# A change to a kernel

A Trainium2 kernel in raw Bass. Each change is traced through the code before it is run; then its result is given, and at the end why.

## The inputs

From the reference program:

~~~python
kernel_name = 'mk_decoder_preln_d1_seqx_r4_b667c4'
~~~

The reference program's inputs, by name, type and shape:

~~~text
x: float32 [4, 512, 256]
ctx_1024: float32 [4, 1601, 256]
L0_attn_Wz_f: float32 [256, 256]
L0_attn_bz_f: float32 [256]
L0_attn_Wh_f: float32 [256, 256]
L0_attn_bh_f: float32 [256]
L0_attn_Wz_b: float32 [256, 256]
L0_attn_bz_b: float32 [256]
L0_attn_Wh_b: float32 [256, 256]
L0_attn_bh_b: float32 [256]
L0_attn_W_out: float32 [512, 256]
L0_attn_b_out: float32 [256]
L0_xattn_Wq: float32 [256, 256]
L0_xattn_Wk: float32 [256, 256]
L0_xattn_Wv: float32 [256, 256]
L0_ffn_Wq: float32 [256, 512]
L0_ffn_bq: float32 [512]
L0_ffn_bn_gamma: float32 [64]
L0_ffn_bn_beta: float32 [64]
L0_ffn_sub_key0: float32 [32, 32]
L0_ffn_sub_key1: float32 [32, 32]
L0_ffn_expert_down: float32 [256, 256]
L0_ffn_expert_up: float32 [256, 256]
~~~

## The kernel

This version passes the check below. Parts that the changes do not touch are left out, as marked.

~~~python
import concourse.bass as bass
from concourse import mybir
from contextlib import ExitStack
F32 = mybir.dt.float32
F32R = mybir.dt.float32r
ALU = mybir.AluOpType
ACT = mybir.ActivationFunctionType
AX = mybir.AxisListType
P = 128
BATCH, SEQ, D = 4, 512, 256
TOKENS = BATCH * SEQ
TPB = SEQ // P
TILES = TOKENS // P
DC = D // P
CTX = 1601
CT = -(-CTX // P)
# ... lines 17 to 22 left out
HEADS, QD = 8, 64
HALF = QD // 2
KEYS, TOPK, EXPERTS = 32, 4, 256
QC = HEADS * QD // P
ATT_SCALE = float(D) ** -0.5
# ... lines 28 to 30 left out
    def sb(self, name, shape, dt=F32):
        return self.ctx.enter_context(self.nc.sbuf_tensor(f"{self.name}_{name}", shape, dt))
    def ps(self, name, shape, dt=F32):
        return self.ctx.enter_context(self.nc.psum_tensor(f"{self.name}_{name}", shape, dt))
    def sem(self, name):
        return self.ctx.enter_context(self.nc.semaphore(f"{self.name}_{name}"))
# ... lines 37 to 56 left out
        last = pe.matmul(out, ll, rh, start=False, stop=(i == n - 1))
    return last
def rstd_tail(dve, link, ve, root, y, t, u, rstd):
    link(dve.reciprocal(y, root))
    link(dve.tensor_tensor(t, y, y, ALU.mult))
    link(dve.scalar_tensor_tensor(out=u, in0=t, scalar=-0.5, in1=ve, op0=ALU.mult, op1=ALU.mult))
    return dve.scalar_tensor_tensor(out=rstd, in0=u, scalar=1.5, in1=y, op0=ALU.add, op1=ALU.mult)
def stage_gru(nc, keep, d):
    x_all, ident, mv2 = keep["x"], keep["ident"], keep["mv2"]
    Mh, Ml, WvTh, WvTl = keep["Mh"], keep["Ml"], keep["WvTh"], keep["WvTl"]
    q0h, q0l = keep["qT0"]
    with ExitStack() as ctx:
        st = Stage(nc, ctx, "gru")
        LEFT = keep["moments_left"]
        ZB = 3
# ... lines 72 to 83 left out
        ve, root, y0, t0, u0, rstd = (st.sb(n, [P, TILES]) for n in ("ve", "root", "y0", "t0", "u0", "rstd"))
# ... lines 85 to 89 left out
        hT = st.sb("hT", [P, 2, 2 * DC, SEQ])
        pT = st.ps("pT", [P, DC, SEQ])
        pP = st.ps("pP", [P, 4, SEQ])
        pO = st.ps("pO", [P, 2, 2, D])
# ... lines 94 to 100 left out
        ve_ready, root_ready, nbias_ready = st.sem("ve_ready"), st.sem("root_ready"), st.sem("nbias_ready")
# ... lines 102 to 104 left out
        proj_mm, gates, relu_ready, g_ready, zg_ready, h_ready = (
            st.sem(n) for n in ("proj_mm", "gates", "relu_ready", "g_ready", "zg_ready", "h_ready"))
        ve2_ready, x0_mm, x0_high, x0_low, q0_mm, q0_high = (
            st.sem(n) for n in ("ve2_ready", "x0_mm", "x0_high", "x0_low", "q0_mm", "q0_high"))
        xb_ready, out_mm, x2_ready = st.sem("xb_ready"), st.sem("out_mm"), st.sem("x2_ready")
# ... lines 110 to 112 left out
        FIRST = 6
        UNITS = 2 * DC
# ... lines 115 to 117 left out
        with nc.Block() as block:
# ... lines 119 to 163 left out
            def _(act):
# ... lines 165 to 189 left out
                for b in range(BATCH):
                    for u in range(UNITS):
                        n, way, ch = b * UNITS + u, u // DC, u % DC
                        for i in pieces_at(n):
                            act.wait_ge(ld_piece[i % RAW], 16 * (i // RAW + 1))
                            _, raw, hi, _ = pieces[i]
# ... lines 196 to 225 left out
            def _(dve):
                chained = [0]
                def link(ins):
                    chained[0] += 1
                    ins.then_inc(dve_chain, 1)
                    dve.wait_ge(dve_chain, chained[0])
# ... lines 232 to 282 left out
                def scan(b, u):
# ... lines 284 to 288 left out
                    keepg, add = c[:, n % ZB], z[:, n % ZB]
                    if u >= DC:
                        keepg, add = c[:, n % ZB, ::-1], z[:, n % ZB, ::-1]
# ... lines 292 to 356 left out
            def _(pe):
# ... lines 358 to 373 left out
                def output(b, t):
                    if t == 0:
                        pe.wait_ge(h_ready, UNITS * (b + 1))
                        if b >= 1:
                            pe.wait_ge(x2_ready, b)
                    for k in range(2 * DC):
                        last = pe.matmul(pO[:, t // 2, t % 2], hT[:, b % 2, k, t * P:(t + 1) * P], wout[:, k],
                                         start=(k == 0), stop=(k == 2 * DC - 1))
                    last.then_inc(out_mm, 1)
                def last_output(b):
                    def add(k, t):
# ... lines 385 to 441 left out
def stage_attention(nc, keep, d):
    x_all, ident, mv2, mv3 = keep["x"], keep["ident"], keep["mv2"], keep["mv3"]
# ... lines 444 to 446 left out
    KB = -(-CPAD // SEQ)
    RING = 3
    GROUPS = [range(i, min(i + 4, CT)) for i in range(0, CT, 4)]
# ... lines 450 to 479 left out
    with ExitStack() as ctx:
        st = Stage(nc, ctx, "att")
        ve, root, y0, t0, u0, rstd = (st.sb(n, [P, TILES]) for n in ("ve", "root", "y0", "t0", "u0", "rstd"))
# ... lines 483 to 495 left out
        pS = st.ps("pS", [P, KB * SEQ])
        pA = st.ps("pA", [P, SEQ])
        pR = st.ps("pR", [P, RING, SEQ])
        dve_chain, root_ready, ve_ready, xn_ready = (st.sem(n) for n in ("dve_chain", "root_ready", "ve_ready", "xn_ready"))
# ... lines 500 to 502 left out
        score_mm, max_ready, exp_ready, rinv_ready = (st.sem(n) for n in ("score_mm", "max_ready", "exp_ready", "rinv_ready"))
# ... lines 504 to 520 left out
        def half(it, which, n):
# ... lines 522 to 543 left out
        with nc.Block() as block:
            @block.sync
            def _(sp):
# ... lines 547 to 551 left out
            def _(pool):
                for m in (cTh[1], cTl[1]):
                    pool.memset(m[:, :, CTX:CPAD].bitcast(F32), 0.0).then_inc(pad_set, 1)
                for g in range(TILES):
                    for i in pieces_at(g):
                        pool.wait_ge(piece_hi, i + 1)
                        wait_context(pool, i)
                        _, raw, hi, lo = pieces[i]
                        pool.tensor_tensor(lo, raw(i % RAW), hi.bitcast(F32), ALU.subtract).then_inc(piece_lo, 1)
            @block.scalar
            def _(act):
# ... lines 563 to 577 left out
                def piece_high(i):
                    act.wait_ge(ld_piece[i % RAW], 16 * (i // RAW + 1))
                    wait_context(act, i)
                    _, raw, hi, _ = pieces[i]
                    act.activation(hi, raw(i % RAW), ACT.Copy).then_inc(piece_hi, 1)
                for g in range(TILES + 2):
                    if 0 <= g - 2 < TILES:
                        values(g - 2)
                    left = list(pieces_at(g)) if g < TILES else []
                    for it in SLOTS[g]:
                        if it[0] == "E":
# ... lines 589 to 592 left out
                            act.activation(prob[:, g % 2], pS[:, 0:CTX], ACT.Exp, bias=nmax[:, g % 2:g % 2 + 1],
                                           scale=ATT_SCALE, accum_out=rowsum[:, g % 2:g % 2 + 1]).then_inc(exp_ready, 1)
# ... lines 595 to 604 left out
            def _(dve):
                chained = [0]
                def note(ins):
                    ins.then_inc(dve_chain, 1)
                    chained[0] += 1
                    return chained[0]
                def link(ins):
                    dve.wait_ge(dve_chain, note(ins))
# ... lines 613 to 630 left out
                def output(g):
                    n = place[("O", g, 0)]
                    dve.wait_ge(bank_full, n + 1)
                    dve.tensor_tensor(x_all[:, g], pR[:, n % RING, 0:D], x_all[:, g], ALU.add).then_inc(bank_free, 1)
# ... lines 635 to 638 left out
                def row_max(g):
                    h = g % 2
                    for j in range(KB):
                        for it in lows(g, j):
                            low(it)
                        dve.wait_ge(score_mm, KB * g + j + 1)
# ... lines 645 to 650 left out
                    dve.tensor_scalar(nmax[:, h:h + 1], tmax[:, h:h + 1], -ATT_SCALE, None, ALU.mult).then_inc(max_ready, 1)
                left = range(keep["moments_left"] * TPB, TILES)
# ... lines 653 to 658 left out
                dve.tensor_scalar(ve[:, TPB:], mv2[:, TPB:, 1], LN_EPS, None, ALU.add).then_inc(ve_ready, 1)
                for g in range(TILES + 2):
# ... lines 661 to 675 left out
                    if g == 0:
                        dve.wait_ge(root_ready, 1)
# ... lines 678 to 680 left out
                    if g == TPB + 1:
                        dve.wait_ge(x3_ready, TPB)
                        dve.tensor_scalar(ve[:, 0:TPB], mv3[:, 0:TPB, 1], LN_EPS, None, ALU.add).then_inc(ve_ready, 1)
                    if g == TILES - 1:
                        dve.wait_ge(root_ready, 2)
# ... lines 686 to 688 left out
            def _(pe):
                def scores(g):
                    b, t = g // TPB, g % TPB
                    if b >= 1:
                        pe.wait_ge(bank_free, place[("Q", b, DC - 1)] + 1)
                    if b >= 1 and t == 0:
                        pe.wait_ge(piece_lo, PIECES * b)
                        pe.wait_ge(pad_set, 2)
                    if g >= 1:
                        pe.wait_ge(exp_ready, g)
                    for j in range(KB):
                        for it in between_scores(g, j):
                            item(it)
                        a, e = j * SEQ, min((j + 1) * SEQ, CPAD)
                        split_products(pe, pS[:, a:e], [
                            (tuple(q[:, k, t * P:(t + 1) * P] for q in qT[b % 2]),
                             (cTh[b % 2][:, k, a:e], cTl[b % 2][:, k, a:e])) for k in range(DC)]).then_inc(score_mm, 1)
                def item(it):
# ... lines 707 to 728 left out
                    elif kind == "Q":
                        pe.wait_ge(bank_free, place[("X", a, DC - 1)] + 1)
# ... lines 731 to 748 left out
                for g in range(TILES + 2):
                    if g < TILES:
                        scores(g)
                    for it in SLOTS[g]:
                        if it[0] not in "ES" and it not in early(g):
                            item(it)
def stage_ffn(nc, keep, d):
    x_all, ident, mv3 = keep["x"], keep["ident"], keep["mv3"]
    wqh, wql = keep["wqh"], keep["wql"]
# ... lines 758 to 766 stand in the diff
    QS = BATCH * QC
    ES = BATCH * DC
    with ExitStack() as ctx:
        st = Stage(nc, ctx, "ffn")
        down = st.sb("down", [P, DC, D])
        dnh, dnl = (st.sb(n, [P, DC, D], F32R) for n in ("dnh", "dnl"))
        up = st.sb("up", [P, DC, D])
        bq = st.sb("bq", [P, QC])
# ... lines 775 to 811 stand in the diff
        pK = pN = st.ps("pK", [P, SEQ])
        pB = st.ps("pB", [P, SEQ])
        def query_bank(n):
            return pO[:, n % 4] if n % 4 < 2 else pS[:, n % 4 - 2]
        def expert_bank(m):
            return pO[:, m % 4] if m % 4 < 2 else pT[:, m % 4 - 2]
        ld_down, ld_small, ld_key, ld_up = st.sem("ld_down"), st.sem("ld_small"), st.sem("ld_key"), st.sem("ld_up")
        zeroed, pair_ready, const_ready, dve_chain = (st.sem(n) for n in ("zeroed", "pair_ready", "const_ready", "dve_chain"))
        ve_ready, root_ready, down_high, down_low = (st.sem(n) for n in ("ve_ready", "root_ready", "down_high", "down_low"))
        keyn_ready, key_mm, key_ready = st.sem("keyn_ready"), st.sem("key_mm"), st.sem("key_ready")
        xn_ready, xT_mm, xTh_ready, xTl_ready = (st.sem(n) for n in ("xn_ready", "xT_mm", "xTh_ready", "xTl_ready"))
# ... lines 823 to 844 stand in the diff
            elif n < FIRST_ACT:
                eng.wait_ge(q_ready_pool, QC * (n - FIRST_POOL) + chunks)
            else:
                eng.wait_ge(q_ready_act, QC * (n - FIRST_ACT) + chunks)
# ... lines 849 to 857 stand in the diff
                sp.dma_start(bq[:], d["fbq"]).then_inc(ld_small, 16)
                sp.dma_start(affine[:], d["bn"]).then_inc(ld_small, 16)
                sp.dma_start(down[:], d["downT"].rearrange("(k p) n -> p k n", p=P)).then_inc(ld_down, 16)
# ... lines 861 to 868 stand in the diff
                    sp.wait_ge(y_ready, i + 1)
                    sp.dma_start(o[i], x_all[:, i]).then_inc(stored, 16)
                sp.wait_ge(stored, 16 * TILES)
# ... lines 872 to 902 stand in the diff
                    if i < LASTS:
                        outer(pool, i, 0, HEADS // 2).then_inc(prod_ready, 1)
                        pool.wait_ge(prod_ready, i + 1)
                        last = prod[:, i % PB, 0, EXPERTS - 1:EXPERTS]
# ... lines 907 to 919 stand in the diff
                        last = act.activation(xTs[b][0][:, k], pT[:, k], ACT.Copy)
                    last.then_inc(xTh_ready, 1)
                act.wait_ge(ld_small, 32)
                for b in range(BATCH):
                    for j in range(QC):
                        n = b * QC + j
                        act.wait_ge(query_mm, n + 1)
                        act.activation(qT[:, j, b * SEQ:(b + 1) * SEQ], query_bank(n), ACT.Identity,
                                       bias=bq[:, j:j + 1]).then_inc(query_read, 1)
# ... lines 929 to 940 stand in the diff
                        act.activation(q, q, ACT.Identity, scale=bn[:, 0:1], bias=bn[:, 1:2])\
                            .then_inc(q_ready_act, 1)
                def squared(n):
                    if n >= 1:
                        act.wait_ge(norm_mm, n)
                    for c in range(QC):
# ... lines 947 to 994 stand in the diff
                chained = [0]
                def note(ins):
                    ins.then_inc(dve_chain, 1)
                    chained[0] += 1
                    return chained[0]
                def need(count):
                    dve.wait_ge(dve_chain, count)
                def link(ins):
                    need(note(ins))
# ... lines 1004 to 1011 left out
                def low(b):
                    dve.wait_ge(xTh_ready, b)
                    for k in range(DC):
                        last = dve.tensor_tensor(xTs[b][1][:, k], pT[:, k], xTs[b][0][:, k].bitcast(F32), ALU.subtract)
# ... lines 1016 to 1022 stand in the diff
                link(dve.tensor_reduce(ku[:], keysq[:], AX.X, ALU.add))
                dve.tensor_scalar(k2[:], ku[:], NORM_EPS ** 2, None, ALU.max).then_inc(ve_ready, 1)
                for b in range(BATCH):
                    for j in range(QC):
                        n = b * QC + j
                        dve.wait_ge(query_read, n + 1)
                        last = dve.bn_stats(stats[:, n], qT[:, j, b * SEQ:(b + 1) * SEQ])
                        if j == 1 and b + 1 < BATCH:
                            low(b + 1)
# ... lines 1032 to 1040 stand in the diff
                    if b == 1:
                        dve.wait_ge(key_mm, 1)
                        dve.tensor_copy(keyT[:], pK[:, 0:P]).then_inc(key_ready, 1)
                link(last)
                dve.bn_aggr(mv[:], stats[:]).then_inc(mv_ready, 1)
                dve.wait_ge(avg_mm, 1)
                dve.tensor_scalar(avg[:, 1:2], pB[:, 1:2], BN_EPS, None, ALU.add)
# ... lines 1048 to 1056 stand in the diff
                def normed(n):
                    for c in range(QC):
                        q = qT[:, c, n * COLS:(n + 1) * COLS]
# ... lines 1060 to 1147 stand in the diff
                    dve.wait_ge(weight_mm, i - PB + 1)
                    a = note(outer(dve, i, 0, 1))
# ... lines 1150 to 1204 stand in the diff
                    pe.wait_ge(xn_ready, b)
                    if b >= 2:
# ... lines 1207 to 1212 left out
                def expert_product(m):
                    b, c = m // DC, m % DC
                    if m < 2:
                        pe.wait_ge(query_read, QS - 3 + m)
                    elif m < 4:
                        pe.wait_ge(xTl_ready, BATCH - 1)
                    else:
                        pe.wait_ge(gelu_ready, m - 3)
                    split_products(pe, expert_bank(m), [
                        ((dnh[:, k, c * P:(c + 1) * P], dnl[:, k, c * P:(c + 1) * P]), (xTs[b][0][:, k], xTs[b][1][:, k]))
                        for k in range(DC)]).then_inc(expert_mm, 1)
                def norms(n):
                    pe.wait_ge(sq_ready, n + 1)
                    if n >= 1:
                        pe.wait_ge(n2_ready, n)
                    for t in range(PER):
                        for c in range(QC):
                            a = t * HALVES + 4 * c
                            last = pe.matmul(pN[:, a:a + 4], sq[:, c, t * P:(t + 1) * P], group_of[:], start=True, stop=True)
                    last.then_inc(norm_mm, 1)
                def scores(i):
                    wait_query(pe, i // PER, QC)
                    if i >= 2:
                        pe.wait_ge(s_ready, i - 1)
                    for c in range(QC):
                        last = pe.matmul(pS[:, i % 2, c * P:(c + 1) * P], qT[:, c, i * P:(i + 1) * P], keyT[:],
                                         start=True, stop=True)
                    last.then_inc(score_mm, 1)
                def sum_heads(i):
# ... lines 1242 to 1262 stand in the diff
                        pe.wait_ge(xTl_ready, b)
                    for j in range(QC):
# ... lines 1265 to 1272 left out
                    if b == 1:
                        pe.wait_ge(keyn_ready, 1)
                        pe.transpose(pK[:, 0:P], keyn[:], ident[:]).then_inc(key_mm, 1)
# ... lines 1276 to 1280 left out
                for m in range(1, 3):
                    expert_product(m)
# ... lines 1283 to 1316 stand in the diff
        keep = {"x": st.sb("x", [P, TILES, D]), "ident": st.sb("ident", [P, P]), "mv2": st.sb("mv2", [P, TILES, 2]),
                "mv3": st.sb("mv3", [P, TILES, 2]), "moments_left": BATCH - 2}
        for n in ("Mh", "Ml", "WvTh", "WvTl"):
            keep[n] = st.sb(n, [P, DC, D], F32R)
# ... lines 1321 to 1363 left out
~~~

## The check

Each version is built for the chip and then run in the instruction-level simulator with its race detector on. The run must end, and the outputs must be finite and agree with the reference within bounds. A version can fail by a data race, a semaphore race, a deadlock, NaN or inf, wrong values, a read of memory that it has not written, or a refusal by the build. The simulator fills memory that was never written with NaN and refuses most reads of bytes that still belong to an earlier tile. The race detector takes semaphore waits and drains, with what follows from them, as order. Queue order serves between TensorE's matmuls and transposes, except in the row-tile case below; on another engine it does not order a compute instruction's write after an earlier compute instruction's read, whatever the distance. It also counts as data races, when nothing orders them, two engines on one PSUM bank and 32-partition quadrant, reads included; two matmuls from different row tiles of one tiling mode into one bank and quadrant; and two Pool instructions in which different Q7 cores both read or both write the same 16 partitions, the cores being counted from each operand's start partition. A wait on an engine's compute instruction covers its earlier compute instructions. Most reads of SBUF or PSUM bytes last written under another tensor's name are refused, padding included.

## Change 1, to the kernel above

~~~diff
--- before.py
+++ after.py
@@ -758,9 +758,11 @@
     PER = 2
     GROUPS = TILES // PER
     HALVES = 2 * HEADS
-    ROW = KEYS + TOPK
-    ABOVE = 8.0
+    PAD = TOPK
+    ROW = KEYS + PAD
+    ABOVE = 3.0e38
     FIRSTS = EXPERTS // KEYS
+    NEAR = KEYS + FIRSTS
     COLS = PER * P
     WEIGH, SUM = 5, 3
     PB = 3
@@ -775,37 +777,35 @@
         affine = st.sb("affine", [P, 2])
         key = st.sb("key", [P, P])
         keysq, keyn, keyT = st.sb("keysq", [P, P]), st.sb("keyn", [P, P]), st.sb("keyT", [P, P])
-        k2, kroot, ky, kt, ku, kinv = (st.sb(n, [P, 1]) for n in ("k2", "kroot", "ky", "kt", "ku", "kinv"))
+        k2, ku, kinv = (st.sb(n, [P, 1]) for n in ("k2", "ku", "kinv"))
         pair = st.sb("pair", [P, P])
         group_of = st.sb("group_of", [P, 4])
-        ve, root, y0, t0, u0, rstd = (st.sb(n, [P, TILES]) for n in ("ve", "root", "y0", "t0", "u0", "rstd"))
+        mhalf = st.sb("mhalf", [P, 1])
+        ve, rstd = (st.sb(n, [P, TILES]) for n in ("ve", "rstd"))
         xn = st.sb("xn", [P, 2, TPB, D])
         xTs = [keep["xT0"]] + [[st.sb(f"xT{b}{n}", [P, DC, SEQ], F32R) for n in "hl"] for b in range(1, BATCH)]
         qT = st.sb("qT", [P, QC, TOKENS])
         gT = st.sb("gT", [P, DC, TOKENS])
         stats = st.sb("stats", [P, QS, 6])
         mv, avg = st.sb("mv", [P, 2]), st.sb("avg", [P, 2])
-        nmean, diff, bve, broot, by, bt, bu, brstd = (
-            st.sb(n, [P, 1]) for n in ("nmean", "diff", "bve", "broot", "by", "bt", "bu", "brstd"))
+        nmean, diff, bve, brstd = (st.sb(n, [P, 1]) for n in ("nmean", "diff", "bve", "brstd"))
         bn = st.sb("bn", [P, 2])
         sq = st.sb("sq", [P, QC, COLS])
-        n2, nroot, ny, nt, nu, ninv = (st.sb(n, [P, 2, PER * HALVES]) for n in ("n2", "nroot", "ny", "nt", "nu", "ninv"))
-        s = st.sb("s", [P, 2, PER, HALVES, ROW])
-        picked = st.sb("picked", [P, PER, HALVES, ROW])
+        n2, ninv = (st.sb(n, [P, 2, PER * HALVES]) for n in ("n2", "ninv"))
+        s = st.sb("s", [P, 2, PER, HEADS, 2 * ROW])
+        picked = st.sb("picked", [P, PER, HEADS, 2 * ROW])
         top = st.sb("top", [P, 2, PER, HALVES, 2 * TOPK])
-        e = st.sb("e", [P, 2, PER, HALVES, KEYS])
-        etop = st.sb("etop", [P, 2, PER, HALVES, TOPK])
-        total = st.sb("total", [P, PER, HEADS, 2])
-        inv = st.sb("inv", [P, PER, HEADS, 2])
-        both = st.sb("both", [P, PER * HEADS])
-        raw1 = st.sb("raw1", [P, PER * HEADS, FIRSTS])
-        sum1, rest, restn = (st.sb(n, [P, PER, HEADS]) for n in ("sum1", "rest", "restn"))
+        ttop = st.sb("ttop", [P, 2, PER * HALVES, TOPK])
+        e = st.sb("e", [P, 2, PER, HEADS, NEAR])
+        total = st.sb("total", [P, PER * HEADS, 2])
+        inv = st.sb("inv", [P, PER * HEADS, 2])
+        near = st.sb("near", [P, 2, PER * HEADS, NEAR])
+        share = st.sb("share", [P, PER * HEADS, FIRSTS])
+        own = st.sb("own", [P, PER])
         first = st.sb("first", [P, 2, PER, HEADS, FIRSTS])
-        second = st.sb("second", [P, 2, PER, HEADS, KEYS])
         clamped = st.sb("clamped", [P, 2, PER])
         prod = st.sb("prod", [P, PB, HEADS, EXPERTS])
         hT = st.sb("hT", [P, 2, DC, P])
-        y = st.sb("y", [P, 2, D])
         pT = pW = st.ps("pT", [P, DC, SEQ])
         pO = st.ps("pO", [P, 2, SEQ])
         pS = st.ps("pS", [P, 2, SEQ])
@@ -823,22 +823,18 @@
         query_mm, query_read, expert_mm, gelu_ready = (
             st.sem(n) for n in ("query_mm", "query_read", "expert_mm", "gelu_ready"))
         mv_ready, avg_mm, bn_ready = st.sem("mv_ready"), st.sem("avg_mm"), st.sem("bn_ready")
-        sq_ready, norm_mm, n2_ready, nroot_ready = (
-            st.sem(n) for n in ("sq_ready", "norm_mm", "n2_ready", "nroot_ready"))
+        sq_ready, norm_mm, n2_ready, ninv_ready = (
+            st.sem(n) for n in ("sq_ready", "norm_mm", "n2_ready", "ninv_ready"))
         q_ready_dve, q_ready_pool, q_ready_act = (st.sem(n) for n in ("q_ready_dve", "q_ready_pool", "q_ready_act"))
-        score_mm, s_ready, top_ready, e_ready, etop_ready = (
-            st.sem(n) for n in ("score_mm", "s_ready", "top_ready", "e_ready", "etop_ready"))
-        weights_ready, prod_ready, prod_done, part_ready, weight_mm, h_ready, out_mm = (
-            st.sem(n) for n in ("weights_ready", "prod_ready", "prod_done", "part_ready", "weight_mm", "h_ready", "out_mm"))
-        out_read, y_ready, stored = st.sem("out_read"), st.sem("y_ready"), st.sem("stored")
-        ADD = WEIGH + 2
-        POOL_ADDS = TILES - WEIGH
+        score_mm, s_ready, scaled, top_ready, e_ready, ttop_ready, etop_ready, picked_ready = (
+            st.sem(n) for n in ("score_mm", "s_ready", "scaled", "top_ready", "e_ready", "ttop_ready", "etop_ready",
+                                "picked_ready"))
+        weights_ready, prod_ready, prod_done, weight_mm, h_ready, out_mm = (
+            st.sem(n) for n in ("weights_ready", "prod_ready", "prod_done", "weight_mm", "h_ready", "out_mm"))
+        y_ready, stored = st.sem("y_ready"), st.sem("stored")
         FIRST_POOL, FIRST_ACT = 2, 4
-        LEFT = TILES - WEIGH + 1
         LASTS = TILES - PER
         SHARE = 5
-        FOLDED = (4, 2)
-        FOLD_AT = (12, 13)
         def wait_query(eng, n, chunks):
             if n < FIRST_POOL:
                 eng.wait_ge(q_ready_dve, QC * n + chunks)
@@ -849,9 +845,10 @@
         def outer(eng, i, a, b):
             n, t = i // PER, i % PER
             shape = [P, b - a, FIRSTS, KEYS]
+            second = near[:, n % 2, t * HEADS + a:t * HEADS + b, 0:KEYS]
             return eng.tensor_tensor(prod[:, i % PB, a:b].rearrange("p h (i j) -> p h i j", j=KEYS),
                                      first[:, n % 2, t, a:b].unsqueeze(3).broadcast_to(shape),
-                                     second[:, n % 2, t, a:b].unsqueeze(2).broadcast_to(shape), ALU.mult)
+                                     second.unsqueeze(2).broadcast_to(shape), ALU.mult)
         with nc.Block() as block:
             @block.sync
             def _(sp):
@@ -861,8 +858,8 @@
                 sp.wait_ge(zeroed, 1)
                 for h in range(2):
                     for half in range(2):
-                        q = (2 * h + half) * HALF
-                        sp.dma_start(key[q:q + HALF, q:q + HALF], d["keys"][half]).then_inc(ld_key, 16)
+                        r, q = (2 * h + 1 - half) * HALF, (2 * h + half) * HALF
+                        sp.dma_start(key[r:r + HALF, q:q + HALF], d["keys"][half]).then_inc(ld_key, 16)
                 sp.dma_start(up[:], d["up"].rearrange("(c p) n -> p c n", p=P)).then_inc(ld_up, 16)
                 o = d["out"].rearrange("b (t p) d -> (b t) p d", p=P)
                 for i in range(TILES):
@@ -872,31 +869,51 @@
             @block.gpsimd
             def _(pool):
                 pool.memset(key[:], 0.0).then_inc(zeroed, 1)
+                pool.memset(mhalf[:], -0.5).then_inc(const_ready, 1)
+                def inverse_root(out, value):
+                    return pool.tensor_tensor(out, value, mhalf[:].broadcast_to([P, out.shape[1]]), ALU.pow)
+                pool.wait_ge(const_ready, 1)
+                pool.wait_ge(ve_ready, 1)
+                inverse_root(rstd[:, TPB:], ve[:, TPB:]).then_inc(root_ready, 1)
                 pool.memset(pair[:], 0.0).then_inc(pair_ready, 1)
                 pool.memset(group_of[:], 0.0).then_inc(const_ready, 1)
                 for n, off in enumerate((0, QD, -QD)):
                     pool.wait_ge(pair_ready, n + 1)
                     pool.affine_select(out=pair[:], in_=pair[:], compare_op=ALU.not_equal, fill=0.5, base=off,
                                        pattern=[[-1, P]], channel_multiplier=1).then_inc(pair_ready, 1)
-                pool.wait_ge(const_ready, 1)
+                pool.wait_ge(ve_ready, 2)
+                inverse_root(kinv[:], k2[:]).then_inc(root_ready, 1)
+                pool.wait_ge(root_ready, 2)
+                pool.wait_ge(const_ready, 2)
                 pool.wait_ge(pair_ready, 4)
                 for q in range(4):
-                    pool.memset(group_of[q * HALF:(q + 1) * HALF, q:q + 1], 1.0).then_inc(const_ready, 1)
-                pool.wait_ge(const_ready, 5)
-                pool.memset(s[:, :, :, :, KEYS:ROW], ABOVE).then_inc(const_ready, 1)
+                    pool.memset(group_of[q * HALF:(q + 1) * HALF, q ^ 1:(q ^ 1) + 1], 1.0).then_inc(const_ready, 1)
+                pool.wait_ge(const_ready, 6)
+                pool.memset(s[:, :, :, :, 0:PAD], ABOVE).then_inc(const_ready, 1)
+                pool.memset(s[:, :, :, :, 2 * ROW - PAD:], ABOVE).then_inc(const_ready, 1)
+                pool.wait_ge(ve_ready, 3)
+                inverse_root(brstd[:], bve[:]).then_inc(root_ready, 1)
                 pool.wait_ge(bn_ready, 1)
                 for n in range(FIRST_POOL, FIRST_ACT):
                     for c in range(QC):
                         q = qT[:, c, n * COLS:(n + 1) * COLS]
                         pool.tensor_scalar(q, q, bn[:, 0:1], bn[:, 1:2], ALU.mult, ALU.add).then_inc(q_ready_pool, 1)
-                def add_output(i):
-                    pool.wait_ge(out_read, i + 1)
-                    pool.tensor_tensor(x_all[:, i], y[:, i % 2], x_all[:, i], ALU.add).then_inc(y_ready, 1)
-                for i in range(TILES):
+                def inverse_norms(n):
+                    pool.wait_ge(n2_ready, n + 1)
+                    inverse_root(ninv[:, n % 2], n2[:, n % 2]).then_inc(ninv_ready, 1)
+                def scale(i):
                     n, t = i // PER, i % PER
-                    if t == 0:
-                        for j in range(max(i - ADD, 0), i - ADD + PER):
-                            add_output(j)
+                    pool.wait_ge(s_ready, i + 1)
+                    pool.wait_ge(ninv_ready, n + 1)
+                    if n >= 2:
+                        pool.wait_ge(weights_ready, n - 1)
+                    by = ninv[:, n % 2, t * HALVES:(t + 1) * HALVES].rearrange("p (h s) -> p h s", s=2)
+                    pool.tensor_tensor(e[:, n % 2, t, :, 0:KEYS], s[:, n % 2, t, :, PAD:ROW],
+                                       by[:, :, 0:1].broadcast_to([P, HEADS, KEYS]), ALU.mult)
+                    pool.tensor_tensor(e[:, n % 2, t, :, KEYS:NEAR], s[:, n % 2, t, :, ROW:ROW + FIRSTS],
+                                       by[:, :, 1:2].broadcast_to([P, HEADS, FIRSTS]), ALU.mult).then_inc(scaled, 1)
+                def products(i):
+                    n, t = i // PER, i % PER
                     pool.wait_ge(weights_ready, n + 1)
                     if i >= PB:
                         pool.wait_ge(weight_mm, i - PB + 1)
@@ -907,13 +924,20 @@
                         pool.tensor_tensor(last, last, clamped[:, n % 2, t:t + 1], ALU.add).then_inc(prod_done, 1)
                         outer(pool, i, HEADS // 2, HEADS).then_inc(prod_done, 1)
                     else:
-                        outer(pool, i, SHARE, HEADS).then_inc(part_ready, 1)
-                for i in range(TILES - ADD, POOL_ADDS):
-                    add_output(i)
+                        outer(pool, i, SHARE, HEADS).then_inc(prod_done, 1)
+                inverse_norms(0)
+                scale(0)
+                scale(1)
+                inverse_norms(1)
+                for n in range(GROUPS):
+                    for t in range(PER):
+                        if n + 1 < GROUPS:
+                            scale(PER * (n + 1) + t)
+                        products(PER * n + t)
+                    if n + 2 < GROUPS:
+                        inverse_norms(n + 2)
             @block.scalar
             def _(act):
-                act.wait_ge(ve_ready, 1)
-                act.activation(root[:, TPB:], ve[:, TPB:], ACT.Sqrt).then_inc(root_ready, 1)
                 def high(b):
                     act.wait_ge(xT_mm, b)
                     for k in range(DC):
@@ -929,12 +953,8 @@
                         if j == 1 and b + 1 < BATCH:
                             high(b + 1)
                     if b == 0:
-                        act.wait_ge(ve_ready, 2)
-                        act.activation(kroot[:], k2[:], ACT.Sqrt).then_inc(root_ready, 1)
                         act.wait_ge(ld_down, 16)
                         act.activation(dnh[:], down[:], ACT.Copy).then_inc(down_high, 1)
-                act.wait_ge(ve_ready, 3)
-                act.activation(broot[:], bve[:], ACT.Sqrt).then_inc(root_ready, 1)
                 def normed(n):
                     for c in range(QC):
                         q = qT[:, c, n * COLS:(n + 1) * COLS]
@@ -947,48 +967,51 @@
                         wait_query(act, n, c + 1)
                         last = act.activation(sq[:, c], qT[:, c, n * COLS:(n + 1) * COLS], ACT.Square)
                     last.then_inc(sq_ready, 1)
-                def norm_root(n):
-                    act.wait_ge(n2_ready, n + 1)
-                    act.activation(nroot[:, n % 2], n2[:, n % 2], ACT.Sqrt).then_inc(nroot_ready, 1)
+                def gelu(m):
+                    b, c = m // DC, m % DC
+                    act.wait_ge(expert_mm, m + 1)
+                    act.activation(gT[:, c, b * SEQ:(b + 1) * SEQ], expert_bank(m), ACT.Gelu).then_inc(gelu_ready, 1)
+                def take_scores(i):
+                    act.wait_ge(score_mm, i + 1)
+                    if i >= 2 * PER:
+                        act.wait_ge(picked_ready, i - 2 * PER + 1)
+                        act.wait_ge(scaled, i - 2 * PER + 1)
+                    act.activation(s[:, (i // PER) % 2, i % PER, :, PAD:2 * ROW - PAD],
+                                   pS[:, i % 2].rearrange("p (h k) -> p h k", k=2 * KEYS), ACT.Copy).then_inc(s_ready, 1)
                 def exponentials(i):
                     n, t = i // PER, i % PER
-                    act.wait_ge(s_ready, i + 1)
-                    if n >= 2:
-                        act.wait_ge(weights_ready, n - 1)
-                    act.activation(e[:, n % 2, t], s[:, n % 2, t, :, 0:KEYS], ACT.Exp).then_inc(e_ready, 1)
+                    act.wait_ge(scaled, i + 1)
+                    act.activation(e[:, n % 2, t], e[:, n % 2, t], ACT.Exp).then_inc(e_ready, 1)
+                def top_exponentials(n):
+                    act.wait_ge(ttop_ready, n + 1)
+                    act.activation(ttop[:, n % 2], ttop[:, n % 2], ACT.Exp).then_inc(etop_ready, 1)
                 def read_output(i):
                     act.wait_ge(out_mm, i + 1)
-                    if i >= 2:
-                        act.wait_ge(y_ready, i - 1)
-                    act.activation(y[:, i % 2], pO[:, i % 2, 0:D], ACT.Copy).then_inc(out_read, 1)
-                for n in range(2):
-                    squared(n)
-                    norm_root(n)
+                    act.activation(x_all[:, i], pO[:, i % 2, 0:D], ACT.Copy).then_inc(y_ready, 1)
+                for m in range(3):
+                    gelu(m)
+                take_scores(0)
+                take_scores(1)
+                squared(0)
+                squared(1)
+                for m in range(3, ES):
+                    gelu(m)
                 squared(2)
                 for n in range(GROUPS):
-                    if n >= 1 and n + 1 < GROUPS:
-                        if n + 1 >= FIRST_ACT:
-                            normed(n + 1)
-                        if n + 1 > 2:
-                            squared(n + 1)
                     for t in range(PER):
                         i = PER * n + t
+                        if 2 <= i + 1 < TILES:
+                            take_scores(i + 1)
                         exponentials(i)
-                        if t == 0 and i - WEIGH - 1 >= 0:
+                        if t == PER - 1:
+                            top_exponentials(n)
+                        if t == 0 and 3 <= n + 2 < GROUPS:
+                            if n + 2 >= FIRST_ACT:
+                                normed(n + 2)
+                            squared(n + 2)
+                        if i - WEIGH - 1 >= 0:
                             read_output(i - WEIGH - 1)
-                    act.wait_ge(top_ready, 2 * PER * (n + 1))
-                    act.activation(etop[:, n % 2], top[:, n % 2, :, :, TOPK:], ACT.Exp).then_inc(etop_ready, 1)
-                    if n >= 1 and n + 1 < GROUPS:
-                        norm_root(n + 1)
-                    if PER * n - WEIGH >= 0:
-                        read_output(PER * n - WEIGH)
-                    if n == 0:
-                        for m in range(ES):
-                            b, c = m // DC, m % DC
-                            act.wait_ge(expert_mm, m + 1)
-                            act.activation(gT[:, c, b * SEQ:(b + 1) * SEQ], expert_bank(m), ACT.Gelu)\
-                                .then_inc(gelu_ready, 1)
-                for i in range(TILES - WEIGH - 1, POOL_ADDS):
+                for i in range(TILES - WEIGH - 1, TILES):
                     read_output(i)
             @block.vector
             def _(dve):
@@ -1016,7 +1039,6 @@
                     last.then_inc(xTl_ready, 1)
                 dve.tensor_scalar(ve[:, TPB:], mv3[:, TPB:, 1], LN_EPS, None, ALU.add).then_inc(ve_ready, 1)
                 dve.wait_ge(root_ready, 1)
-                link(rstd_tail(dve, link, ve[:, TPB:], root[:, TPB:], y0[:, TPB:], t0[:, TPB:], u0[:, TPB:], rstd[:, TPB:]))
                 normalise(1)
                 dve.wait_ge(ld_key, 64)
                 link(dve.tensor_tensor(keysq[:], key[:], key[:], ALU.mult))
@@ -1032,9 +1054,7 @@
                             if b + 2 < BATCH:
                                 normalise(b + 2)
                     if b == 0:
-                        dve.wait_ge(ve_ready, 2)
                         dve.wait_ge(root_ready, 2)
-                        link(rstd_tail(dve, link, k2[:], kroot[:], ky[:], kt[:], ku[:], kinv[:]))
                         dve.tensor_scalar(keyn[:], key[:], kinv[:], None, ALU.mult).then_inc(keyn_ready, 1)
                         dve.wait_ge(down_high, 1)
                         dve.tensor_tensor(dnl[:], down[:], dnh[:].bitcast(F32), ALU.subtract).then_inc(down_low, 1)
@@ -1048,9 +1068,7 @@
                 dve.tensor_scalar(nmean[:], pB[:, 0:1], -1.0, None, ALU.mult)
                 link(dve.tensor_tensor(diff[:], mv[:, 0:1], pB[:, 0:1], ALU.subtract))
                 dve.tensor_scalar(bve[:], diff[:], diff[:], avg[:, 1:2], ALU.mult, ALU.add).then_inc(ve_ready, 1)
-                dve.wait_ge(ve_ready, 3)
                 dve.wait_ge(root_ready, 3)
-                link(rstd_tail(dve, link, bve[:], broot[:], by[:], bt[:], bu[:], brstd[:]))
                 link(dve.tensor_tensor(bn[:, 0:1], affine[:, 0:1], brstd[:], ALU.mult))
                 dve.tensor_scalar(bn[:, 1:2], bn[:, 0:1], nmean[:], affine[:, 1:2], ALU.mult, ALU.add).then_inc(bn_ready, 1)
                 dve.wait_ge(bn_ready, 1)
@@ -1060,88 +1078,64 @@
                         dve.tensor_scalar(q, q, bn[:, 0:1], bn[:, 1:2], ALU.mult, ALU.add).then_inc(q_ready_dve, 1)
                 def squares(n):
                     dve.wait_ge(norm_mm, n + 1)
+                    if n >= 2:
+                        dve.wait_ge(ninv_ready, n - 1)
                     dve.tensor_scalar(n2[:, n % 2], pN[:, 0:PER * HALVES], NORM_EPS ** 2, None, ALU.max)\
                         .then_inc(n2_ready, 1)
-                def inverse_norm_steps(n):
-                    h = n % 2
-                    yy, t, u = ny[:, h], nt[:, h], nu[:, h]
-                    dve.wait_ge(nroot_ready, n + 1)
-                    a = note(dve.reciprocal(yy, nroot[:, h]))
-                    yield
-                    need(a)
-                    a = note(dve.tensor_tensor(t, yy, yy, ALU.mult))
-                    yield
-                    need(a)
-                    a = note(dve.scalar_tensor_tensor(out=u, in0=t, scalar=-0.5, in1=n2[:, h], op0=ALU.mult,
-                                                      op1=ALU.mult))
-                    yield
-                    need(a)
-                    norms_at.append(note(dve.scalar_tensor_tensor(out=ninv[:, h], in0=u, scalar=1.5, in1=yy,
-                                                                  op0=ALU.add, op1=ALU.mult)))
-                    yield
                 def top_scores(i):
                     n, t = i // PER, i % PER
                     h = n % 2
-                    dve.wait_ge(score_mm, i + 1)
-                    need(norms_at[n])
-                    if n >= 2:
-                        dve.wait_ge(e_ready, PER * (n - 1))
-                    scale = ninv[:, h, t * HALVES:(t + 1) * HALVES].unsqueeze(2).broadcast_to([P, HALVES, KEYS])
-                    dve.tensor_tensor(s[:, h, t, :, 0:KEYS], pS[:, i % 2].rearrange("p (g k) -> p g k", k=KEYS),
-                                      scale, ALU.mult).then_inc(s_ready, 1)
-                    if t > 0 and i >= WEIGH:
-                        weigh(i - WEIGH)
                     dve.wait_ge(s_ready, i + 1)
-                    if n >= 2:
-                        dve.wait_ge(etop_ready, n - 1)
                     for g in range(HALVES):
-                        ins = dve.max(top[:, h, t, g], s[:, h, t, g])
+                        a = (g % 2) * ROW
+                        ins = dve.max(top[:, h, t, g], s[:, h, t, g // 2, a:a + ROW])
                         if g % HEADS == HEADS - 1:
                             ins.then_inc(top_ready, 1)
+                    if i >= WEIGH:
+                        weigh(i - WEIGH)
                     if i == 0:
+                        squares(0)
+                    if i == 1:
                         squares(1)
+                    dve.wait_ge(top_ready, 2 * i + 2)
+                    if t == PER - 1:
+                        dve.wait_ge(ninv_ready, n + 1)
+                        dve.tensor_tensor(ttop[:, h], top[:, h, :, :, TOPK:].rearrange("p t g k -> p (t g) k"),
+                                          ninv[:, h].unsqueeze(2).broadcast_to([P, PER * HALVES, TOPK]),
+                                          ALU.mult).then_inc(ttop_ready, 1)
                     for g in range(HALVES):
-                        if g % HEADS == 0:
-                            dve.wait_ge(top_ready, 2 * i + g // HEADS + 1)
-                        last = dve.match_replace(picked[:, t, g], top[:, h, t, g], s[:, h, t, g], ABOVE)
-                    picked_at.append(note(last))
-                def weights(n, norm_step):
+                        a = (g % 2) * ROW
+                        last = dve.match_replace(picked[:, t, g // 2, a:a + ROW], top[:, h, t, g],
+                                                 s[:, h, t, g // 2, a:a + ROW], ABOVE)
+                    last.then_inc(picked_ready, 1)
+                def weights(n):
                     h = n % 2
-                    mark = picked[:].rearrange("p t (h s) k -> p (t h) s k", s=2)
-                    ex = e[:, h].rearrange("p t (h s) k -> p (t h) s k", s=2)
+                    mark = picked[:].rearrange("p t h k -> p (t h) k")[:, :, PAD:PAD + NEAR]
+                    ex = e[:, h].rearrange("p t h k -> p (t h) k")
                     dve.wait_ge(etop_ready, n + 1)
-                    sums = note(dve.tensor_reduce(total[:].rearrange("p t h s -> p (t h s)"),
-                                                  etop[:, h].rearrange("p t g k -> p (t g) k"), AX.X, ALU.add))
+                    sums = note(dve.tensor_reduce(total[:].rearrange("p h s -> p (h s)"), ttop[:, h], AX.X, ALU.add))
                     dve.wait_ge(e_ready, PER * (n + 1))
-                    need(picked_at[PER * n + PER - 1])
-                    own = note(dve.scalar_tensor_tensor(out=raw1[:], in0=mark[:, :, 0, 0:FIRSTS], scalar=ABOVE / 2,
-                                                        in1=ex[:, :, 0, 0:FIRSTS], op0=ALU.is_gt, op1=ALU.mult))
+                    dve.wait_ge(picked_ready, PER * (n + 1))
+                    if n >= 2:
+                        dve.wait_ge(prod_done, 2 * PER * (n - 1))
+                    masked = note(dve.scalar_tensor_tensor(out=near[:, h], in0=mark, scalar=ABOVE / 2, in1=ex,
+                                                           op0=ALU.is_gt, op1=ALU.mult))
                     need(sums)
                     inverse = note(dve.reciprocal(inv[:], total[:]))
-                    if n >= 2:
-                        dve.wait_ge(prod_done, 2 * PER * (n - 1))
-                    dve.scalar_tensor_tensor(out=second[:, h].rearrange("p t h k -> p (t h) k"),
-                                             in0=mark[:, :, 1, 0:KEYS], scalar=ABOVE / 2, in1=ex[:, :, 1],
-                                             op0=ALU.is_gt, op1=ALU.mult)
-                    need(own)
-                    owned = note(dve.tensor_reduce(sum1[:].rearrange("p t h -> p (t h)"), raw1[:], AX.X, ALU.add))
                     need(inverse)
-                    product = note(dve.tensor_tensor(both[:].rearrange("p (t h) -> p t h", t=PER), inv[:, :, :, 0],
-                                                     inv[:, :, :, 1], ALU.mult))
-                    next(norm_step)
+                    need(masked)
+                    part = [P, PER * HEADS, FIRSTS]
+                    shares = note(dve.tensor_tensor(share[:], near[:, h, :, KEYS:NEAR], inv[:, :, 1:2].broadcast_to(part),
+                                                    ALU.mult))
+                    need(shares)
+                    owned = note(dve.tensor_reduce(own[:], share[:].rearrange("p (t h) i -> p t (h i)", t=PER), AX.X,
+                                                   ALU.add))
+                    ins = dve.tensor_tensor(first[:, h].rearrange("p t h i -> p (t h) i"), share[:],
+                                            inv[:, :, 0:1].broadcast_to(part), ALU.mult)
+                    note(ins)
                     need(owned)
-                    left = note(dve.tensor_tensor(rest[:], total[:, :, :, 0], sum1[:], ALU.subtract))
-                    next(norm_step)
-                    need(left)
-                    left = note(dve.tensor_tensor(restn[:], rest[:], inv[:, :, :, 0], ALU.mult))
-                    next(norm_step)
-                    need(left)
-                    dve.tensor_reduce(clamped[:, h], restn[:], AX.X, ALU.add)
-                    need(product)
-                    dve.tensor_tensor(first[:, h].rearrange("p t h i -> p (t h) i"), raw1[:],
-                                      both[:].unsqueeze(2).broadcast_to([P, PER * HEADS, FIRSTS]),
-                                      ALU.mult).then_inc(weights_ready, 1)
-                    next(norm_step)
+                    dve.tensor_scalar(clamped[:, h], own[:], -1.0, float(HEADS), ALU.mult, ALU.add)\
+                        .then_inc(weights_ready, 1)
                 def shared_products(i):
                     n, t = i // PER, i % PER
                     dve.wait_ge(weights_ready, n + 1)
@@ -1150,55 +1144,30 @@
                     outer(dve, i, 1, SHARE)
                     last = prod[:, i % PB, 0, EXPERTS - 1:EXPERTS]
                     need(a)
-                    parts_at.append(note(dve.tensor_tensor(last, last, clamped[:, n % 2, t:t + 1], ALU.add)))
-                def fold(i):
-                    dve.wait_ge(part_ready, i - LASTS + 1)
-                    need(parts_at[i - LASTS])
-                    n = HEADS
-                    while n > FOLDED[i - LASTS]:
-                        n //= 2
-                        last = dve.tensor_tensor(prod[:, i % PB, 0:n], prod[:, i % PB, 0:n], prod[:, i % PB, n:2 * n],
-                                                 ALU.add)
-                        if n > FOLDED[i - LASTS]:
-                            link(last)
-                    last.then_inc(prod_done, 2)
+                    dve.tensor_tensor(last, last, clamped[:, n % 2, t:t + 1], ALU.add).then_inc(prod_done, 1)
                 def weigh(i):
                     dve.wait_ge(weight_mm, i + 1)
                     if i >= 2:
                         dve.wait_ge(out_mm, i - 1)
                     dve.tensor_tensor(hT[:, i % 2], pW[:, i % 2, 0:DC * P].rearrange("p (c n) -> p c n", n=P),
                                       gT[:, :, i * P:(i + 1) * P], ALU.mult).then_inc(h_ready, 1)
-                def output(i):
-                    dve.wait_ge(out_mm, i + 1)
-                    dve.wait_ge(y_ready, i)
-                    dve.tensor_tensor(x_all[:, i], pO[:, i % 2, 0:D], x_all[:, i], ALU.add).then_inc(y_ready, 1)
-                norms_at, picked_at, parts_at = [], [], []
                 normed(0)
                 normed(1)
-                squares(0)
-                for _ in inverse_norm_steps(0):
-                    pass
-                dve.wait_ge(const_ready, 6)
+                dve.wait_ge(const_ready, 8)
                 for i in range(TILES):
                     n, t = i // PER, i % PER
-                    if t == 0 and i >= WEIGH:
-                        weigh(i - WEIGH)
                     top_scores(i)
                     if t == PER - 1:
-                        if 1 <= n and n + 1 < GROUPS:
-                            squares(n + 1)
+                        if n + 2 < GROUPS:
+                            squares(n + 2)
                         if i == TILES - 1:
                             weigh(i - WEIGH + 1)
-                        weights(n, inverse_norm_steps(n + 1) if n + 1 < GROUPS else iter(range(PER * 2)))
+                        weights(n)
                 shared_products(LASTS)
+                weigh(LASTS - 2)
                 shared_products(LASTS + 1)
-                for i in range(LEFT, TILES):
-                    if i in FOLD_AT:
-                        fold(LASTS + FOLD_AT.index(i))
+                for i in range(LASTS - 1, TILES):
                     weigh(i)
-                    if i - 1 >= POOL_ADDS:
-                        output(i - 1)
-                output(TILES - 1)
             @block.tensor
             def _(pe):
                 def transposes(b):
@@ -1242,21 +1211,18 @@
                     if i >= 2:
                         pe.wait_ge(h_ready, i - 1)
                     pe.wait_ge(prod_done, 2 * (i + 1))
-                    heads = HEADS if i < LASTS else FOLDED[i - LASTS]
                     for c in range(DC):
-                        for h in range(heads):
+                        for h in range(HEADS):
                             last = pe.matmul(pW[:, i % 2, c * P:(c + 1) * P], prod[:, i % PB, h, c * P:(c + 1) * P],
-                                             ident[:], start=(h == 0), stop=(h == heads - 1))
+                                             ident[:], start=(h == 0), stop=(h == HEADS - 1), is_transpose=True)
                     last.then_inc(weight_mm, 1)
                 def mix(i):
+                    if i >= 2:
+                        pe.wait_ge(y_ready, i - 1)
+                    pe.matmul(pO[:, i % 2, 0:D], ident[:], x_all[:, i], start=True, stop=False)
                     pe.wait_ge(h_ready, i + 1)
-                    if i >= 2:
-                        if i - 2 < POOL_ADDS:
-                            pe.wait_ge(out_read, i - 1)
-                        else:
-                            pe.wait_ge(y_ready, i - 1)
                     for c in range(DC):
-                        last = pe.matmul(pO[:, i % 2, 0:D], hT[:, i % 2, c], up[:, c], start=(c == 0), stop=(c == DC - 1))
+                        last = pe.matmul(pO[:, i % 2, 0:D], hT[:, i % 2, c], up[:, c], start=False, stop=(c == DC - 1))
                     last.then_inc(out_mm, 1)
                 for b in range(BATCH):
                     if b >= 1:
@@ -1283,34 +1249,32 @@
                 pe.wait_ge(const_ready, 6)
                 pe.wait_ge(key_ready, 1)
                 pe.wait_ge(query_read, QS)
+                scores(0)
                 norms(0)
-                scores(0)
+                scores(1)
                 norms(1)
-                scores(1)
-                expert_product(3)
+                for m in range(3, ES):
+                    expert_product(m)
                 scores(2)
                 norms(2)
                 scores(3)
-                for m in range(4, ES):
-                    expert_product(m)
                 pe.wait_ge(gelu_ready, ES)
                 pe.wait_ge(ld_up, 16)
-                for i in range(TILES):
+                for i in range(2, TILES):
                     n, t = i // PER, i % PER
-                    if t == PER - 1 and 2 <= n and n + 1 < GROUPS:
-                        norms(n + 1)
-                    if 3 <= i and i + 1 < TILES:
-                        scores(i + 1)
+                    if i + 2 < TILES:
+                        scores(i + 2)
                     if 0 <= i - WEIGH - 1:
                         mix(i - WEIGH - 1)
                     if 0 <= i - SUM:
                         sum_heads(i - SUM)
-                mix(TILES - WEIGH - 1)
+                    if t == 0 and n + 2 < GROUPS:
+                        norms(n + 2)
                 for i in range(TILES - SUM, TILES):
-                    mix(i - 2)
+                    mix(i - 3)
                     sum_heads(i)
-                mix(TILES - 2)
-                mix(TILES - 1)
+                for i in range(TILES - 3, TILES):
+                    mix(i)
 def program(nc, d):
     with ExitStack() as ctx:
         st = Stage(nc, ctx, "keep")
~~~

### Trace

1. Hunks in diff order.
 - Constants: `PAD` 4, `ROW` 36, `ABOVE` 3.0e38, `NEAR` 40.
 - Buffers: root and Newton temporaries go; `mhalf`, `ttop`, `near`, `share`, `own` arrive; `s`, `picked`, `e` are laid out per head.
 - Semaphores: `nroot_ready`, `part_ready`, `out_read` go; `ninv_ready`, `scaled`, `ttop_ready`, `picked_ready` arrive.
 - `outer` takes `second` from `near`.
 - Key DMAs move to block row r, column q.
 - Pool: `pow` inverse roots, `group_of` column `q ^ 1`, two pad memsets of `s`, `scale`, `products`.
 - ScalarE: no square roots; `gelu`, `take_scores`, `top_exponentials` are new and the start is reordered.
 - VectorE: `squares`, `top_scores`, `weights` and the tail are rewritten.
 - TensorE: `sum_heads` gains `is_transpose`, `mix` adds `x_all` through `ident`, and `scores`, `norms` and the expert products are reordered.

2. Layout. One head holds 72 floats: pad 0:4, keys 4:36, keys 36:68, pad 68:72. `a = (g % 2) * ROW` gives windows 0:36 and 36:72, each with 32 keys and four pads. `take_scores` writes 4:68 and the memsets write 0:4 and 68:72, so all bytes are written. `dve.max` returns four pads and then the top four; `match_replace` marks those with 3.0e38. `mark` is 4:44, which is 40 wide, as is `e`. Consistent.

3. Does swapping halves mix them up? For h=0, half=0: r=32, q=0, so dims 0:32 produce score columns 32:64, position 1. `group_of[0:32, 1]` puts that norm in column 1. Half=1 gives position 0. `second` reads 0:KEYS and the first index reads KEYS:NEAR, and `inv[:, :, 1:2]` normalises the latter. The halves agree throughout.

4. `const_ready` now counts mhalf 1, group_of 2, four memsets 3 to 6, pads 7 and 8. TensorE's wait for 6 covers `group_of`, and VectorE's wait for 8 covers the pads. Pool's wait for 2 precedes the four partial memsets. All these increments are on Pool.

5. Inverse roots. `ve_ready` 1, 2, 3 come from VectorE in order; Pool answers with `root_ready` 1, 2, 3, and VectorE waits for each before reading `rstd`, `kinv`, `brstd`. `pair` is complete before Pool waits for `ve_ready` 3, so the batch-norm average is not held by it. The operands are fp32 SBUF, which Pool may touch. Whether `pow` is accepted there as a two-tensor operation, the Trainium skill does not say.

6. Slot reuse.
 - `s` slot i is rewritten after `picked_ready` and `scaled` reach i-3: for i=4 both reach 1, so readers of item 0 are done.
 - `e` for n=2 waits `weights_ready` 1.
 - `picked` is rewritten by VectorE after `need(masked)`.
 - `ttop` is rewritten two groups later, after `need(sums)` and the `etop_ready` wait.
 - `near` and `first` for n=2 wait `prod_done` 4, which is both increments of items 0 and 1.
 
 No unordered access appears in these.

7. Start of TensorE's second phase. The new order is `scores(0)`, `norms(0)`, `scores(1)`, `norms(1)`, then `expert_product(3)` onwards. `scores(0)` has no `s_ready` wait for i<2 and brings `score_mm` to 1. `norms(0)` begins with `pe.wait_ge(sq_ready, n + 1)`, so it needs `sq_ready` 1.

8. Who gives `sq_ready` 1? Only `squared(0)` on ScalarE, by `last.then_inc(sq_ready, 1)`. The lines before it there are `for m in range(3): gelu(m)`, `take_scores(0)`, `take_scores(1)`, then `squared(0)`. Can the gelus finish? They need `expert_mm` 3. Products 1 and 2 stand in the printed loop before this phase; product 0 would be in a left-out line. Taking them as issued, the gelus finish. `take_scores(0)` waits for `score_mm` 1, met by step 7. It writes `s` and gives `s_ready` 1.

9. `take_scores(1)` executes `act.wait_ge(score_mm, i + 1)`, so `score_mm` must be 2. Could anything other than `scores(1)` raise it? `scores` increments once per call by `last.then_inc(score_mm, 1)`, and no other printed line does so. `scores(1)` stands after `norms(0)` on TensorE. The Trainium skill's TensorE page allows only LDWEIGHTS to be pulled ahead, with matmuls in program order; a queue wait in front of `norms(0)` therefore also holds `scores(1)`. The cycle:
 - TensorE is in `norms(0)` at `sq_ready >= 1`, with `sq_ready` 0.
 - ScalarE is in `take_scores(1)` at `score_mm >= 2`, with `score_mm` 1.
 - `squared(0)` lies behind the second, `scores(1)` behind the first.

10. Can another engine break it? Pool stops in `inverse_norms(0)` at `n2_ready` 1. VectorE can run the max of item 0 after `s_ready` 1, then stops in `squares(0)` at `norm_mm` 1, which is `norms(0)` itself. Neither increments `sq_ready` or `score_mm`. The old program ran `squared` on ScalarE before any score work and kept the score read on VectorE, so this dependence is new.

11. Remaining places. `mix(i)` waits `y_ready` i-1 before overwriting its `pO` bank, and ScalarE writes `x_all` only after `out_mm`. TensorE's tail issues sums 13, 14, 15 with mixes 10, 11, 12, then mixes 13 to 15: all covered. `sum_heads` accumulates fp32 transposes; the skill's statement that transposes never accumulate concerns 1- and 2-byte elements. `weigh` for items 0 to 10 runs inside `top_scores` 5 to 15, item 11 comes before the last `weights`, and 12 onwards are in the tail. None of these is reached before the stop.

12. Weighing. The cycle of step 9 involves two in-order engines and single-source semaphores, so it would be met on every schedule, at the first norm group. Ahead of it could come only a refusal, over `pow` on Pool or the accumulating transpose, for which nothing printed speaks. No race was found in the work issued before the stop. The forecast is a hang, with TensorE on `sq_ready` and ScalarE on `score_mm`.

Verdict before the run: it deadlocks (chance of passing: 3 in 100).

### Result

The version deadlocked.

~~~text
DeadlockException: Deadlock detected!
simulate(): machine quiescent with 58 timeline(s) still parked — deadlock:
  core 0 I-4281: parked on SemWait { wait: SyncWait { sync_type: semaphore, id: 217, ant_name: Some("ffn_y_ready"), wait_mode: sem_ge_imm, wait_value: Some(1), wait_reg: None }, receive_overhead_ns: 0 }
  core 0 I-4358: parked on SemWait { wait: SyncWait { sync_type: semaphore, id: 198, ant_name: Some("ffn_n2_ready"), wait_mode: sem_ge_imm, wait_value: Some(1), wait_reg: None }, receive_overhead_ns: 35 }
  core 0 I-4591: parked on SemWait { wait: SyncWait { sync_type: semaphore, id: 203, ant_name: Some("ffn_score_mm"), wait_mode: sem_ge_imm, wait_value: Some(2), wait_reg: None }, receive_overhead_ns: 8 }
  core 0 I-4931: parked on SemWait { wait: SyncWait { sync_type: semaphore, id: 197, ant_name: Some("ffn_norm_mm"), wait_mode: sem_ge_imm, wait_value: Some(1), wait_reg: None }, receive_overhead_ns: 7 }
[cut]
~~~

## Trying a fix

Steps 7 to 9 found this fault. `ffn_score_mm` at 2 is ScalarE in `take_scores(1)`; `ffn_norm_mm` and `ffn_n2_ready` at 1 are VectorE and Pool from step 10, and `ffn_y_ready` at 1 is the store queue. TensorE's wait falls in the cut. `squared(0)` must precede `take_scores(1)`.

~~~diff
--- before.py
+++ after.py
@@ -992,6 +992,6 @@
                     gelu(m)
                 take_scores(0)
+                squared(0)
                 take_scores(1)
-                squared(0)
                 squared(1)
                 for m in range(3, ES):
~~~

ScalarE now follows TensorE's order: `squared(0)` releases `norms(0)`, then `scores(1)` releases `take_scores(1)`. `squared(1)` needs `norm_mm` 1, and `norms(1)` needs `n2_ready` 1, which VectorE gives after item 0; neither closes a cycle. No buffer or count changes. The later waits, recounted to the tail, are met. What remains is work never reached so far: `pow` over the norms, `match_replace` with 3.0e38 and the accumulating fp32 transpose. Chance of passing: 83 in 100.

The patched version failed with a semaphore race.

~~~text
SemaphoreRace: PE (I-6348) waits for semaphore $213 ffn_prod_done >= 28, which can be met by Pool (I-4528) (incremented it to 27), Pool (I-4529) (incremented it to 28) and also by Pool (I-4528) (incremented it to 27), DVE (I-5660) (incremented it to 31): on hardware the wait may pass after either.
~~~

### A second try, on top of the first

The first fault is gone: TensorE has passed the norms and scores, and a second fault shows. `pe.wait_ge(prod_done, 2 * (i + 1))` is 28 for item 13. Items 0 to 13 bring 28 Pool increments, the last two being the message's 27 and 28. The change also gives `prod_done` to VectorE, in `shared_products`. That engine waits for `weights_ready` and, for items 14 and 15, `weight_mm` 12 and 13, which sums 11 and 12 give. Nothing orders it after Pool's item 13, so its increment, 31 in this run, can stand in for Pool's second half. Item 14's wait for 30 has the same slip: VectorE's share of 15 can replace Pool's share of 14. VectorE gets a semaphore of its own.

~~~diff
--- before.py
+++ after.py
@@ -833,4 +833,5 @@
             st.sem(n) for n in ("weights_ready", "prod_ready", "prod_done", "weight_mm", "h_ready", "out_mm"))
         y_ready, stored = st.sem("y_ready"), st.sem("stored")
+        share_done = st.sem("share_done")
         FIRST_POOL, FIRST_ACT = 2, 4
         LASTS = TILES - PER
@@ -1145,5 +1146,5 @@
                     last = prod[:, i % PB, 0, EXPERTS - 1:EXPERTS]
                     need(a)
-                    dve.tensor_tensor(last, last, clamped[:, n % 2, t:t + 1], ALU.add).then_inc(prod_done, 1)
+                    dve.tensor_tensor(last, last, clamped[:, n % 2, t:t + 1], ALU.add).then_inc(share_done, 1)
                 def weigh(i):
                     dve.wait_ge(weight_mm, i + 1)
@@ -1211,5 +1212,9 @@
                     if i >= 2:
                         pe.wait_ge(h_ready, i - 1)
-                    pe.wait_ge(prod_done, 2 * (i + 1))
+                    if i < LASTS:
+                        pe.wait_ge(prod_done, 2 * (i + 1))
+                    else:
+                        pe.wait_ge(prod_done, LASTS + i + 1)
+                        pe.wait_ge(share_done, i - LASTS + 1)
                     for c in range(DC):
                         for h in range(HEADS):
~~~

Every `prod_done` increment now comes from Pool in order: 28 after item 13, then 29 and 30, which is `LASTS + i + 1` for items 14 and 15. `share_done` reaches 1 and 2 from VectorE alone. VectorE's own waits on `prod_done` end at 24 and keep their meaning. One more semaphore is taken, with `y_ready` at 217 of the 256 on the core, of which some are reserved. Left are a data race the first report hid, and the values through `pow` and the fp32 transposes. Chance of passing: 85 in 100.

The patched version passed the check.

The pass confirms both causes, in the simulator only, as the patched version was not run on a chip. The patch cures both faults. It gives up the placing of both score reads ahead of the squares and takes one more semaphore. "`squared(0)` must precede `take_scores(1)`" is too strong: issuing `scores(1)` before `norms(0)` would also break the cycle. VectorE gives `n2_ready` 1 within item 0, between the maxima and `match_replace`, not after the item. The first try's recount of the later waits missed that those for 28 and 30 could be met too early. The passing run also shows that no data race was left behind the semaphore race.

## Why change 1 failed

The first fault is the cycle of step 9, which is new with the change, as step 10 says.

The second fault has another rule. An increment that a wait for at least a count did not count is safe if it is ordered after the wait, or after the increments that the wait counted. VectorE's increment was ordered after neither. Before the change, VectorE's `prod_done` increments in `fold` came after its wait for `part_ready`, which Pool gave only behind item 13.

A chip would hang on the first fault too, since the waits are part of the program and the Trainium skill's page on debugging hangs names unsatisfiable waits as a cause of hangs.

The trace in hindsight. The forecast was right. Steps 7 to 9 decided it, and the first message bears out step 10.

Step 11 is false where it says of sums 13, 14 and 15 "all covered". The second run shows the race on `sum_heads(13)`. `sum_heads(14)` had it too, from either side: its wait for 30 could also be met by Pool alone, with one increment each in `products(14)` and `products(15)`, while VectorE's share of item 14 was unfinished. The hang had hidden this. The patched version counts VectorE's shares in `share_done`.

Step 8 rested on left-out lines for `expert_product(0)`; the message supports it, as ScalarE got past its three gelus. The pass of the patched version settles step 5's `pow` and step 11's accumulating fp32 transpose for the simulator: the build accepts both, and the outputs agree within the bounds.

To carry over. When a reader such as `take_scores` moves to another engine ahead of work that engine already supplied, list the waits of every engine involved in order and check that no chain of them leads back to something queued behind the first. Where two engines increment one semaphore, check that each increment which a wait does not count is ordered after that wait, or after the increments that it counts.
